# A change to a kernel

A Trainium2 kernel in Tile for eight cores. Each change is traced through the code before it is run; then its result is given, and at the end why.

## The inputs

From the reference program:

~~~python
kernel_name = 'mk_conv_seq_d1_conv_nhwc256_r4_6969c6'
~~~

The reference program's inputs, by name, type and shape, before any split over the cores:

~~~text
x: bfloat16 [16, 56, 56, 64]
L0_conv_mask_h: bfloat16 [8, 56, 56]
L0_conv_mask_w: bfloat16 [8, 56, 56]
L0_conv_pos_w: bfloat16 [3, 3, 1, 64]
L0_conv_pos_b: bfloat16 [64]
L0_conv_ln1_g: bfloat16 [64]
L0_conv_ln1_b: bfloat16 [64]
L0_conv_q_w: bfloat16 [64, 64]
L0_conv_q_b: bfloat16 [64]
L0_conv_k_w: bfloat16 [64, 64]
L0_conv_k_b: bfloat16 [64]
L0_conv_v_w: bfloat16 [64, 64]
L0_conv_v_b: bfloat16 [64]
L0_conv_lepe_w: bfloat16 [5, 5, 1, 64]
L0_conv_lepe_b: bfloat16 [64]
L0_conv_out_w: bfloat16 [64, 64]
L0_conv_out_b: bfloat16 [64]
L0_conv_ln2_g: bfloat16 [64]
L0_conv_ln2_b: bfloat16 [64]
L0_conv_fc1_w: bfloat16 [64, 256]
L0_conv_fc1_b: bfloat16 [256]
L0_conv_fc2_w: bfloat16 [256, 64]
L0_conv_fc2_b: bfloat16 [64]
~~~

## The kernel

This version passes the check below.

~~~python
import math
from concourse import mybir, bass
from concourse.bass_isa import ReduceOp
from concourse.libnrt import PhysicalAddress, get_dma_mask_from_physical, logical_to_physical_core_id
from concourse.kernels.custom_comms.operand import DstId, remote_transfer
AF = mybir.ActivationFunctionType
ALU = mybir.AluOpType
AX = mybir.AxisListType
BF = mybir.dt.bfloat16
F32 = mybir.dt.float32
I32 = mybir.dt.int32
H = 56
NH = 8
CH = 8
NCH = 7
TOK = CH * H
EPS = 1e-6
SCALE = 8 ** -0.5
RANKS = 8
LN_SAFE = 43.0
MASK_SAFE = 62.0
SHIFT = 24.0
VAR_SAFE = 53.0
NEG = -30000.0
def to_rank0(node_id_4, logical):
    phys = lambda lg: logical_to_physical_core_id(lg, node_id_4, trn_type="TRN2")
    me = logical % RANKS
    dst = phys(logical - me)
    masks = [get_dma_mask_from_physical(phys(logical - me + r), dst) for r in range(RANKS)]
    return me, dst, masks[me], sum(bin(m).count("1") for m in masks[1:])
def input_shard_spec():
    return {"x": (("core_a", "core_b", "hbm"), None, None, None)}
def kernel(tc, ins, outs):
    nc = tc.nc
    g = lambda n: ins["L0_conv_" + n][tuple(slice(None) for _ in ins["L0_conv_" + n].shape)]
    out = outs[0]
    mm = nc.tensor.matmul
    V = nc.vector
    S = nc.scalar
    P_ = nc.gpsimd
    E_ = mybir.EngineType
    with (
        tc.sbuf_pool(name="cst", bufs=1) as cst,
        tc.sbuf_pool(name="big", bufs=1) as big,
        tc.sbuf_pool(name="wk", bufs=2) as wk,
        tc.sbuf_pool(name="pp", bufs=4) as ppool,
    ):
        lgcm = tc.psum_pool(name="lg", bufs=2)
        lgp = lgcm.__enter__()
        apcm = tc.psum_pool(name="ap", bufs=4)
        msp = apcm.__enter__()
        mansched = tc.manual_schedule(engines={E_.PE, E_.Activation, E_.DVE})
        mansched.__enter__()
        xt = big.tile([112, 56, 64], BF, name="xt")
        xsrc = ins["x"][:, :, :, :].rearrange("b h w c -> (b h) w c")
        nc.sync.dma_start(out=xt[:, 0:28, :], in_=xsrc[:, 0:28, :])
        nc.sync.dma_start(out=xt[:, 28:56, :], in_=xsrc[:, 28:56, :])
        vrow = {}
        def ld(tile_, base, names, eng):
            r = 0
            for n in names:
                src = g(n)
                if n in ("pos_w", "lepe_w"):
                    src, cnt = src.rearrange("a b o c -> (a b o) c"), (9 if n == "pos_w" else 25)
                elif n == "fc1_b":
                    src, cnt = src.rearrange("(m f) -> m f", m=4), 4
                else:
                    src, cnt = src[None, :], 1
                eng.dma_start(out=tile_[r:r + cnt, 0, :], in_=src)
                vrow[n] = base + r
                r += cnt
        rows0 = cst.tile([10, 2, 64], BF, name="rows0")
        rows1 = cst.tile([5, 2, 64], BF, name="rows1")
        rows2 = cst.tile([34, 2, 64], BF, name="rows2")
        w64 = cst.tile([64, 3, 64], BF, name="w64")
        w64l = cst.tile([64, 5, 64], BF, name="w64l")
        mq = cst.tile([128, 8, 56], BF, name="mq")
        w2s = cst.tile([128, 2, 64], BF, name="w2s")
        ld(rows0, 0, ["pos_w", "pos_b"], S)
        S.preload_act_table_set("natural_log_exp_and_others")
        ld(rows1, 10, ["ln1_g", "ln1_b", "q_b", "k_b", "v_b"], S)
        ident = cst.tile([128, 128], BF, name="ident")
        V.memset(ident[:], 1.0)
        P_.affine_select(out=ident[:], in_=ident[:], compare_op=ALU.is_equal, fill=0.0, base=0,
                         pattern=[[-1, 128]], channel_multiplier=1)
        V.memset(mq[32:64], 0.0)
        V.memset(mq[96:128], 0.0)
        nc.sync.dma_start(out=mq[0:56], in_=g("mask_w").rearrange("n q k -> q n k"))
        nc.sync.dma_start(out=mq[64:120], in_=g("mask_h").rearrange("n q k -> q n k"))
        for i, n in enumerate(["q_w", "k_w", "v_w"]):
            nc.sync.dma_start(out=w64[:, i, :], in_=g(n)[:, :])
        ld(rows2, 15, ["lepe_w", "lepe_b", "out_b", "ln2_g", "ln2_b", "fc1_b", "fc2_b"], nc.sync)
        nc.sync.dma_start(out=w64l[:, 0, :], in_=g("out_w")[:, :])
        nc.sync.dma_start(out=w64l[:, 1:5, :], in_=g("fc1_w").rearrange("c (m f) -> c m f", m=4))
        nc.sync.dma_start(out=w2s[:], in_=g("fc2_w").rearrange("(m f) c -> f m c", m=2))
        hm = cst.tile([128, 4], F32, name="hm")
        P_.memset(hm[:], 1.0)
        for k in range(4):
            hv = hm[32 * k:32 * k + 32, :]
            P_.affine_select(out=hv, in_=hv, compare_op=ALU.is_ge, fill=0.0, base=0,
                             pattern=[[-8, 4]], channel_multiplier=1)
            P_.affine_select(out=hv, in_=hv, compare_op=ALU.is_ge, fill=0.0, base=7,
                             pattern=[[8, 4]], channel_multiplier=-1)
        bm = cst.tile([64, 8, 8], F32, name="bm")
        P_.memset(bm[:], 1.0)
        P_.affine_select(out=bm[:], in_=bm[:], compare_op=ALU.is_ge, fill=0.0, base=0,
                         pattern=[[-8, 8], [0, 8]], channel_multiplier=1)
        P_.affine_select(out=bm[:], in_=bm[:], compare_op=ALU.is_ge, fill=0.0, base=7,
                         pattern=[[8, 8], [0, 8]], channel_multiplier=-1)
        hmz = cst.tile([128, 4], F32, name="hmz")
        inr = cst.tile([128, 1], F32, name="inr")
        attcm = tc.sbuf_pool(name="att", bufs=1)
        att = attcm.__enter__()
        kt = att.tile([128, 64, 64], BF, name="kt")
        qe = att.tile([128, 4, 56, 56], BF, name="qe")
        eq = cst.tile([128, 8, 2, 64], BF, name="eq")
        dwl = cst.tile([128, 2, 3, 3, 128], BF, name="dwl")
        obd = cst.tile([128, 128], BF, name="obd")
        wo4 = cst.tile([128, 4, 2, 64], BF, name="wo4")
        f1 = cst.tile([128, 2, 128], BF, name="f1")
        xp = [big.tile([128, 58, 30], BF, name=f"xp{i}") for i in range(2)]
        vp = big.tile([128, 2, 2, 30, 30], BF, name="vp")
        vs = [att.tile([128, CH, 272], BF, name=f"vs{i}") for i in range(NCH)]
        for sl in (vp[:, :, :, 0:1, :], vp[:, :, :, 29:30, :], vp[:, :, :, 1:29, 0:1], vp[:, :, :, 1:29, 29:30]):
            P_.memset(sl, 0.0)
        P_.memset(kt[:, 0:56, 56:64], 0.0)
        P_.memset(kt[:, 56:64, :], 0.0)
        P_.memset(eq[:, :, :, 56:64], 0.0)
        P_.memset(vs[0][:].rearrange("p a b -> p (a b)").bitcast(F32), 0.0)
        P_.memset(dwl[:].rearrange("p a b c d -> p (a b c d)").bitcast(F32), 0.0)
        for t in vs[1:]:
            P_.memset(t[:].rearrange("p a b -> p (a b)").bitcast(F32), 0.0)
        P_.memset(obd[:], 0.0)
        P_.memset(wo4[:], 0.0)
        warm = msp.tile([128, 4, 128], F32, name="warm", tag="ms")
        def warmup(n):
            for k in range(n):
                mm(warm[:, k % 4], lhsT=ident[:], rhs=ident[:], start=True, stop=True)
        vec = cst.tile([128, 49], F32, name="vec")
        vecb = cst.tile([128, 49], BF, name="vecb")
        vc = lambda n, k=0: vec[:, vrow[n] + k:vrow[n] + k + 1]
        vcb = lambda n, k=0: vecb[:, vrow[n] + k:vrow[n] + k + 1]
        def vecprep(tile_, n, base, dup=True):
            if dup:
                V.tensor_copy(tile_[:, 1, :], tile_[:, 0, :])
            pv = msp.tile([128, 48], F32, name="pv", tag="ms")
            mm(pv[:, 0:n], lhsT=tile_[:], rhs=ident[0:n, 0:n], start=True, stop=True)
            V.tensor_copy(vec[:, base:base + n], pv[:, 0:n])
            V.tensor_copy(vecb[:, base:base + n], pv[:, 0:n])
        for t in xp:
            for sl in (t[:, 0:1, :], t[:, 57:58, :], t[:, 1:57, 0:1], t[:, 1:57, 29:30]):
                V.memset(sl, 0.0)
        dwp = cst.tile([128, 2, 2, 3, 64], BF, name="dwp")
        V.memset(dwp[:].rearrange("p a b c d -> p (a b c d)").bitcast(F32), 0.0)
        avg = cst.tile([128, 128], BF, name="avg")
        V.memset(avg[:], 0.0)
        V.memset(avg[0:64, 0:64], 1.0 / 64)
        V.memset(avg[64:128, 64:128], 1.0 / 64)
        od = cst.tile([128, 2, 2, 2, 8], BF, name="od")
        V.memset(od[:], 0.0)
        for n2 in range(2):
            V.memset(od[0:64, n2, 0, n2, :], 1.0)
            V.memset(od[64:128, n2, 1, n2, :], 1.0)
        ones = cst.tile([128, 1], BF, name="ones")
        V.memset(ones[:], 1.0)
        eps_t = cst.tile([128, 1], F32, name="eps_t")
        V.memset(eps_t[:], EPS)
        shift_t = cst.tile([128, 1], F32, name="shift_t")
        V.memset(shift_t[:], -SHIFT)
        qbd = cst.tile([128, 128], BF, name="qbd")
        kbd = cst.tile([128, 128], BF, name="kbd")
        rid = cst.tile([128, 2, 64], BF, name="rid")
        for t in (qbd, kbd, rid):
            V.memset(t[:], 0.0)
        iid = cst.tile([128, 64], BF, name="iid")
        V.tensor_tensor(iid[:], ident[:, 0:64], ident[:, 64:128], ALU.add)
        for p in range(2):
            V.tensor_copy(rid[64 * p:64 * p + 64, p, :], iid[64 * p:64 * p + 64, :])
        cen = cst.tile([128, 128], BF, name="cen")
        V.tensor_tensor(cen[:], ident[:], avg[:], ALU.subtract)
        id2 = cst.tile([64, 2, 64], BF, name="id2")
        V.tensor_copy(id2[:, 0, :], ident[0:64, 0:64])
        V.tensor_copy(id2[:, 1, :], ident[0:64, 0:64])
        identp = cst.tile([128, 4, 2, 16], BF, name="identp")
        V.tensor_copy(identp[:], ident[:].rearrange("p (i j r) -> p j i r", i=2, j=4))
        def diag(eng, dst, a, K, dx, base):
            hs = slice(64 * a, 64 * a + 64)
            src = vecb[hs, base:base + K * K].rearrange("p (y x) -> p y x", y=K)[:, :, dx:dx + 1]
            eng.tensor_tensor(dst, iid[hs].unsqueeze(1).to_broadcast([64, K, 64]),
                              src.to_broadcast([64, K, 64]), ALU.mult)
        def xpose(q):
            ps = msp.tile([128, 4, 2, 56], F32, name="ms", tag="ms")
            for k in range(4):
                w2 = 4 * q + k
                mm(ps[:, k], lhsT=xt[:, 2 * w2:2 * w2 + 2, :], rhs=ident[0:112, 0:112], start=True, stop=True)
            for i in range(2):
                o_ = xp[i][:, 1:57, 1 + 4 * q:5 + 4 * q].rearrange("p h w -> p w h")
                if i == 0 and q < 3:
                    V.tensor_copy(o_, ps[:, :, i, :])
                else:
                    S.copy(o_, ps[:, :, i, :])
        warmup(20)
        for q in range(3):
            xpose(q)
        vecprep(rows0, 10, 0)
        for q in range(3, 7):
            xpose(q)
        for p in range(2):
            for dx in range(3):
                wpos = p + dx - 1
                pair, a = wpos // 2, wpos % 2
                s = pair + 1 if p == 0 else pair
                diag(V, dwp[64 * a:64 * a + 64, p, s], a, 3, dx, vrow["pos_w"])
        wraw = cst.tile([128, 8, 64], BF, name="wraw")
        wgt = cst.tile([128, 7, 64], BF, name="wgt")
        vg = cst.tile([128, 64], BF, name="vg")
        fb = cst.tile([128, 8], F32, name="fb")
        fbv = cst.tile([128, 2], F32, name="fbv")
        def dense1():
            vecprep(rows1, 5, 10)
            pw = msp.tile([128, 192], F32, name="pw", tag="ms")
            mm(pw[:], lhsT=id2[:], rhs=w64[:], start=True, stop=True)
            V.tensor_copy(wraw[:, 0:3, :], pw[:].rearrange("p (a b) -> p a b", a=3))
            V.tensor_scalar(wgt[:, 0:3, :], wraw[:, 0:3, :], vc("ln1_g"), None, ALU.mult)
        def dense2():
            pwc = msp.tile([128, 3, 64], F32, name="pwc", tag="ms")
            mm(pwc[:], lhsT=cen[:], rhs=wgt[:, 0:3, :], start=True, stop=True)
            pb = msp.tile([128, 8], F32, name="pb", tag="ms")
            for i in range(2):
                hs = slice(64 * i, 64 * i + 64)
                for k in range(3):
                    mm(pb[hs, k:k + 1], lhsT=wraw[hs, k, :], rhs=vcb("ln1_b")[hs], start=True, stop=True)
            for i in range(2):
                hs = slice(64 * i, 64 * i + 64)
                V.tensor_copy(qbd[hs, hs], pwc[hs, 0, :])
                V.tensor_scalar(kbd[hs, hs], pwc[hs, 1, :], SCALE, None, ALU.mult)
            V.tensor_copy(vg[:], pwc[:, 2, :])
            V.tensor_tensor(fb[:, 0:3], pb[:, 0:3], vec[:, vrow["q_b"]:vrow["q_b"] + 3], ALU.add)
        mk = cst.tile([64, 64], BF, name="mk")
        pd = cst.tile([64, 64], F32, name="pd")
        sv = cst.tile([64, 3], F32, name="sv")
        q0 = cst.tile([64, 1], BF, name="q0")
        sb = cst.tile([64, 128], BF, name="sb")
        hb = cst.tile([64, 8], BF, name="hb")
        P_.tensor_copy(hb[:], bm[:, :, 0])
        def spread():
            ps = msp.tile([128, 2, 64], F32, name="gram", tag="ms")
            for k, w in enumerate((qbd, kbd)):
                mm(ps[0:64, k], lhsT=w[0:64, 0:64], rhs=w[0:64, 0:64], start=True, stop=True)
            P_.tensor_copy(q0[:], fb[0:64, 0:1])
            yield
            V.tensor_tensor(mk[:], ps[0:64, 1], bm[:].rearrange("p a b -> p (a b)"), ALU.mult)
            V.tensor_tensor(pd[:], ps[0:64, 0], mk[:], ALU.mult)
            V.tensor_reduce(sv[:, 0:1], pd[:], axis=AX.X, op=ALU.add)
            yield
            ps = msp.tile([128, 1], F32, name="gram2", tag="ms")
            mm(ps[0:64, :], lhsT=mk[:], rhs=q0[:], start=True, stop=True)
            V.tensor_copy(sv[:, 1:2], ps[0:64, :])
            P_.tensor_tensor(sv[:, 1:2], sv[:, 1:2], fb[0:64, 0:1], ALU.mult)
            P_.tensor_tensor(sv[:, 2:3], sv[:, 1:2], sv[:, 0:1], ALU.add)
            P_.tensor_copy(sb[:], sv[:, 2:3].to_broadcast([64, 128]))
            yield
            ps = msp.tile([128, 8], F32, name="gram3", tag="ms")
            mm(ps[:], lhsT=sb[:], rhs=hb[:], start=True, stop=True)
            V.tensor_reduce(inr[:], ps[:], axis=AX.X, op=ALU.max)
            P_.tensor_scalar(inr[:], inr[:], VAR_SAFE, None, ALU.is_le)
            P_.tensor_scalar(hmz[:], hm[:], inr[:, 0:1], None, ALU.mult)
            yield
        def dense3():
            wr = cst.tile([64, 2, 4, 32], BF, name="wr")
            rr1 = cst.tile([5, 2, 4, 32], BF, name="rr1")
            for t_, s_ in ((wr, wraw[0:64, 2, :]), (rr1, rows1[:, 0, :])):
                k = t_.shape[0]
                V.tensor_copy(t_[:], s_.rearrange("p (b c) -> p b c", b=2).unsqueeze(2).to_broadcast([k, 2, 4, 32]))
            pb = msp.tile([128, 2], F32, name="pb2", tag="ms")
            for b in range(2):
                o_ = pb[:, b:b + 1]
                mm(o_, lhsT=wr[:, b].rearrange("p q c -> p (q c)"), rhs=vcb("ln1_b")[0:64], start=True, stop=False)
                mm(o_, lhsT=rr1[:, b].rearrange("p q c -> p (q c)"), rhs=ident[0:5, 4:5], start=False, stop=True)
            V.tensor_copy(fbv[:], pb[:])
        mmax = cst.tile([128, 8], F32, name="mmax")
        mmin = cst.tile([128, 1], F32, name="mmin")
        safe = cst.tile([128, 224], BF, name="safe")
        P_.memset(safe[:], 1.0)
        msub = cst.tile([128, 8, 56], F32, name="msub")
        et = [cst.tile([128, 8, 56], BF, name=f"et{ax}") for ax in range(2)]
        def mask1():
            V.tensor_reduce(mmax[:], mq[:], axis=AX.X, op=ALU.max)
            V.tensor_tensor(msub[:], mq[:], mmax[:].unsqueeze(2).to_broadcast([128, 8, 56]), ALU.subtract)
            S.activation(eq[:, :, 0, 0:56], msub[:], AF.Exp, bias=shift_t[:])
            V.tensor_reduce(mmin[:], msub[:].rearrange("p n k -> p (n k)"), axis=AX.X, op=ALU.min)
            P_.tensor_copy(eq[:, :, 1, 0:56], eq[:, :, 0, 0:56])
        def mask2(ax):
            pe_ = msp.tile([128, 8, 56], F32, name="pe", tag="ms")
            hs = slice(64 * ax, 64 * ax + 56)
            for n in range(8):
                mm(pe_[:, n], lhsT=eq[hs, n], rhs=ident[hs, hs], start=True, stop=True)
            V.tensor_copy(et[ax][:], pe_[:])
        dense1()
        kvb = cst.tile([128, 1], BF, name="kvb")
        ob = cst.tile([128, 1], F32, name="ob")
        operm = cst.tile([128, 128], BF, name="operm")
        vl = cst.tile([128, 2, 26], F32, name="vl")
        vlb = cst.tile([128, 2, 26], BF, name="vlb")
        rl = cst.tile([26, 2, 4, 32], BF, name="rl")
        def rowdup():
            V.tensor_copy(rows2[:, 1, :], rows2[:, 0, :])
            V.tensor_copy(rl[:], rows2[0:26, 0, :].rearrange("p (b c) -> p b c", b=2).unsqueeze(2).to_broadcast([26, 2, 4, 32]))
        def late0():
            vecprep(rows2, 34, 15, dup=False)
            pv = msp.tile([128, 2, 26], F32, name="pv", tag="ms")
            for b in range(2):
                mm(pv[:, b], lhsT=rl[:, b].rearrange("p q c -> p (q c)"), rhs=ident[0:26, 0:26], start=True, stop=True)
            V.tensor_copy(vl[:], pv[:])
            V.tensor_copy(vlb[:], pv[:])
            P_.tensor_copy(id4[:], ident[0:64, 0:64].rearrange("p (b c) -> p b c", b=2).unsqueeze(2).to_broadcast([64, 2, 4, 32]))
            iq = cst.tile([128, 32], BF, name="iq")
            P_.tensor_tensor(iq[:], iid[:, 0:32], iid[:, 32:64], ALU.add)
            span = lambda d: (slice(0, 3), 0, 3) if d == 0 else (slice(0, 2), 1, 2) if d == 1 else (slice(1, 3), 1, 2)
            for b in range(2):
                for sub in range(16):
                    sy, sx, py, px = sub >> 3, sub >> 2 & 1, sub >> 1 & 1, sub & 1
                    q, o = 2 * sy + sx, 2 * py + px
                    (ys, k0, ny), (xs, j0, nx) = span(sy - py), span(sx - px)
                    hs = slice(32 * q, 32 * q + 32)
                    src = vlb[hs, b, 0:25].rearrange("p (y x) -> p y x", y=5)[:, k0::2, j0::2]
                    shp = [32, ny, nx, 32]
                    P_.tensor_tensor(dwl[hs, b, ys, xs, 32 * o:32 * o + 32],
                                     iq[hs].unsqueeze(1).unsqueeze(1).to_broadcast(shp),
                                     src.unsqueeze(3).to_broadcast(shp), ALU.mult)
        def late1():
            pw = ptp.tile([128, 320], F32, name="pw", tag="pt")
            mm(pw[:], lhsT=id2[:], rhs=w64l[:], start=True, stop=True)
            V.tensor_copy(wraw[:, 3:8, :], pw[:].rearrange("p (a b) -> p a b", a=5))
            V.tensor_scalar(wgt[:, 3:7, :], wraw[:, 4:8, :], vc("ln2_g"), None, ALU.mult)
        def late2():
            pwc = ptp.tile([128, 4, 64], F32, name="pwc", tag="pt")
            mm(pwc[:], lhsT=cen[:], rhs=wgt[:, 3:7, :], start=True, stop=True)
            V.tensor_copy(f1[:].rearrange("p m f -> p (m f)"), pwc[:].rearrange("p a b -> p (a b)"))
            for i in range(2):
                hs = slice(64 * i, 64 * i + 64)
                V.tensor_copy(obd[hs, hs], wraw[hs, 3, :])
        def late3():
            pb = ptp.tile([128, 2], F32, name="pb", tag="pt")
            for m in range(2):
                mm(pb[:, m:m + 1], lhsT=wraw[0:64, 4 + 2 * m:6 + 2 * m, :].rearrange("p a b -> p (a b)"),
                   rhs=vcb("ln2_b")[0:64], start=True, stop=True)
            r = vrow["fc1_b"]
            for h in range(2):
                hs = slice(64 * h, 64 * h + 64)
                V.tensor_tensor(fb[hs, 3:5], pb[hs, :], vec[hs, r + h:r + h + 3:2], ALU.add)
            V.tensor_copy(kvb[:], fb[:, 2:3])
        def late4():
            po = ptp.tile([128, 132], F32, name="po", tag="pt")
            mm(po[:, 0:1], lhsT=obd[:], rhs=kvb[:], start=True, stop=True)
            mm(po[:, 4:132], lhsT=identp[:], rhs=obd[:], start=True, stop=True)
            V.tensor_tensor(ob[:], po[:, 0:1], vc("out_b"), ALU.add)
            V.tensor_copy(operm[:], po[:, 4:132])
        id4 = cst.tile([64, 2, 4, 32], BF, name="id4")
        def late5():
            pw = ptp.tile([128, 2, 64], F32, name="pw4", tag="pt")
            for b in range(2):
                mm(pw[:, b], lhsT=id4[:, b].rearrange("p q c -> p (q c)"), rhs=w64l[:, 0, :], start=True, stop=True)
            for q in range(4):
                V.tensor_copy(wo4[32 * q:32 * q + 32, q], pw[32 * q:32 * q + 32])
        x1 = big.tile([128, 56, 56], BF, name="x1")
        vw = big.tile([128, 56, 56], BF, name="vw")
        x2 = big.tile([128, 56, 56], BF, name="x2")
        xh2 = big.tile([128, 56, 56], BF, name="xh2")
        st = {}
        def stats_c(src, key, pc=None):
            if pc is None:
                pc = msp.tile([128, TOK], F32, name="pc", tag="ms")[:]
            mm(pc, lhsT=cen[:], rhs=src, start=True, stop=True)
            def square():
                sq = wk.tile([128, TOK], BF, name="sq", bufs=4)
                S.activation(sq[:], pc, AF.Square)
                st["sq", key] = sq
            return square
        def stats_v(key, pvv=None):
            if pvv is None:
                pvv = msp.tile([128, TOK], F32, name="pvv", tag="ms")[:]
            mm(pvv, lhsT=avg[:], rhs=st["sq", key][:], start=True, stop=True)
            def rstd():
                lv = wk.tile([128, TOK], F32, name="lv")
                S.activation(lv[:], pvv, AF.Ln, bias=eps_t[:])
                rs = wk.tile([128, TOK], BF, name="rs", bufs=3)
                S.activation(rs[:], lv[:], AF.Exp, scale=-0.5)
                st["rs", key] = rs
            return rstd
        def newton(y, x):
            n = x.shape[-1]
            hx, t = (wk.tile([112, 32], F32, name=k)[:, 0:n] for k in ("nhx", "nt"))
            V.tensor_scalar(y.bitcast(I32), x.bitcast(I32), 1, None, ALU.logical_shift_right)
            V.tensor_scalar(y.bitcast(I32), y.bitcast(I32), -1, 0x5F3759DF, ALU.mult, ALU.add)
            V.tensor_scalar(hx, x, -0.5, None, ALU.mult)
            for _ in range(2):
                V.tensor_tensor(t, y, y, ALU.mult)
                V.tensor_tensor(t, t, hx, ALU.mult)
                V.scalar_tensor_tensor(y, t, 1.5, y, ALU.add, ALU.mult)
        def stats_n(cs):
            m = len(cs)
            pool_, tag = (ptp, "pt") if 3 in cs else (plp, "pl")
            nd = pool_.tile([128, 512], F32, name="var", tag=tag)
            for a, c in enumerate(cs):
                sq = st["sq", ("t", c)]
                for k in range(4):
                    x0 = 448 + 8 * a + 2 * k
                    mm(nd[0:112, x0:x0 + 2], lhsT=sq[:, 112 * k:112 * k + 112], rhs=avg[:, 0:128:64],
                       start=True, stop=True)
            def rstd():
                x = wk.tile([112, 32], F32, name="nx")[:, 0:8 * m]
                y = wk.tile([112, 32], F32, name="ny")[:, 0:8 * m]
                V.tensor_scalar(x, nd[0:112, 448:448 + 8 * m], EPS, None, ALU.add)
                newton(y, x)
                for a, c in enumerate(cs):
                    st["y", c] = y[:, 8 * a:8 * a + 8]
            return rstd
        def rb_n(c):
            st["rb", c] = wk.tile([112, 8, 64], BF, name="rb")
            V.tensor_copy(st["rb", c][:], st["y", c].unsqueeze(2).to_broadcast([112, 8, 64]))
        def apply_n(c, w=0):
            rb = st["rb", c]
            nd = ndp.tile([128, 512], F32, name="nd")
            warm_pe(w, nd[:, 0:TOK])
            for k in range(4):
                mm(nd[:, 112 * k:112 * k + 112], lhsT=rb[:, 2 * k:2 * k + 2].rearrange("p i c -> p (i c)"),
                   rhs=ident[0:112, 0:112], start=True, stop=True)
            return lambda: V.tensor_tensor(xh2[:, CH * c:CH * c + CH, :].rearrange("p w h -> p (w h)"), x2f(c),
                                           nd[:, 0:TOK], ALU.mult)
        x1f = lambda c: x1[:, CH * c:CH * c + CH, :].rearrange("p h w -> p (h w)")
        def a_conv(c, p):
            r0 = CH * c
            if p == 0:
                st["px", c] = msp.tile([128, 2, CH, 28], F32, name="px", tag="ms")
            px = st["px", c]
            mats = []
            for s in range(2):
                pair = s - 1 if p == 0 else s
                for dy in range(3):
                    mats.append((dwp[:, p, s, dy, :], dy, pair))
            mats.append((rid[:, p, :], 1, 0))
            for k, (wt, dy, pair) in enumerate(mats):
                for i in range(2):
                    mm(px[64 * i:64 * i + 64, p], lhsT=wt,
                       rhs=xp[i][:, r0 + dy:r0 + dy + CH, 1 + pair:29 + pair],
                       start=(k == 0), stop=(k == len(mats) - 1))
        def a_x1(c):
            x1v = x1[:, CH * c:CH * c + CH, :].rearrange("p h (w a) -> p a h w", a=2)
            V.tensor_scalar(x1v, st["px", c][:], vc("pos_b"), None, ALU.add)
        def a_norm(c):
            xh = wk.tile([128, CH, 56], BF, name="xh")
            V.tensor_tensor(xh[:].rearrange("p h w -> p (h w)"), x1f(c), st["rs", c][:], ALU.mult)
            st["xh", c] = xh
        def a_qk(c):
            r0 = CH * c
            xhf = st["xh", c][:].rearrange("p h w -> p (h w)")
            lg = lgp.tile([128, 2, 512], F32, name="lg")
            pq, pk = lg[:, 0, 0:TOK], lg[:, 1, 0:TOK]
            mm(pq, lhsT=qbd[:], rhs=xhf, start=True, stop=True)
            qb_ = wk.tile([128, CH, 56], BF, name="qb")
            st["qb", c] = qb_
            mm(pk, lhsT=kbd[:], rhs=xhf, start=True, stop=True)
            V.tensor_scalar(qb_[:].rearrange("p h w -> p (h w)"), pq, fb[:, 0:1], None, ALU.add)
            V.tensor_copy(kt[:, r0:r0 + CH, 0:56], pk.rearrange("p (h w) -> p h w", h=CH))
        def a_qe(c, ns, heads=hmz):
            for n in ns:
                V.tensor_scalar(qe[:, n, CH * c:CH * c + CH, :], st["qb", c][:], heads[:, n:n + 1], None, ALU.mult)
        def a_v1(c, pool_=None, tag="ms"):
            xh = st["xh", c]
            pv_ = (pool_ or msp).tile([128, CH, 64], F32, name="pv_", tag=tag)
            for rr in range(CH):
                for i in range(2):
                    hs = slice(64 * i, 64 * i + 64)
                    mm(pv_[64 * i:64 * i + 56, rr], lhsT=xh[hs, rr, :], rhs=vg[hs, :], start=True, stop=True)
            st["pv", c] = pv_
        def a_v2(c):
            xh = st["xh", c]
            lg = lgp.tile([128, 2, 512], F32, name="lg")
            pvp = lg[:, :, 0:224].rearrange("p i (b y x) -> p i b y x", b=2, y=4)
            for b in range(2):
                for q in range(4):
                    for i in range(2):
                        hs = slice(64 * i, 64 * i + 64)
                        mm(pvp[32 * q:32 * q + 32, i, b], lhsT=vg[hs, 32 * b:32 * b + 32],
                           rhs=xh[hs].rearrange("p (y a) (x e) -> p a e y x", a=2, e=2)[:, q // 2, q % 2],
                           start=True, stop=True)
            st["pvp", c] = pvp
        def a_vp(c):
            for b in range(2):
                S.activation(vp[:, :, b, 1 + 4 * c:5 + 4 * c, 1:29], st["pvp", c][:, :, b], AF.Identity, bias=fbv[:, b:b + 1])
        def vevac(vst, pv_, copy, imgs=(0, 1)):
            for i in imgs:
                hs = slice(64 * i, 64 * i + 56)
                o_ = vst[hs].rearrange("p r (n x) -> p r n x", n=2)[:, :, :, 0:128]
                o_ = o_.rearrange("p r n (j y) -> p r n j y", j=4)[:, :, :, :, 16 * i:16 * i + 8]
                copy(o_, pv_[hs].rearrange("p r (j n y) -> p r n j y", j=4, n=2))
        def qk(ax, r0):
            lg = lgp.tile([128, 2, 512], F32, name="lg")
            for rr in range(2):
                r = r0 + rr
                for hf in range(2):
                    for im in range(2):
                        ps_ = slice(64 * im + 32 * hf, 64 * im + 32 * hf + 32)
                        if ax == 0:
                            lhsT, rhs = kt[ps_, r, :], qe[ps_, :, r, :]
                        else:
                            lhsT, rhs = kt[ps_, :, r], qe[ps_, :, :, r]
                        mm(lg[64 * im:64 * im + 64, hf, 224 * rr:224 * rr + 224], lhsT=lhsT, rhs=rhs,
                           start=True, stop=True)
            return lg
        def logits(ax, r0, p2, pr):
            lg = qk(ax, r0)
            p1 = ppool.tile([128, 2, 448], BF, name="p1", bufs=4)
            S.activation(p1[:], lg[:, :, 0:448], AF.Exp)
            def mult():
                e = et[ax][:].rearrange("p (a n) q -> p a (n q)", a=2).unsqueeze(2).to_broadcast([128, 2, 2, 224])
                V.tensor_tensor(p2[:, :, 2 * pr:2 * pr + 2, :], p1[:].rearrange("p a (r x) -> p a r x", r=2), e, ALU.mult)
            return mult
        def av(p2, vst, row, nd):
            for rr in range(4):
                for n2 in range(2):
                    for j in range(4):
                        x0 = 56 * (2 * (j % 2) + n2)
                        mm(nd[32 * j:32 * j + 32, 0, rr, :],
                           lhsT=vst[:, row + rr, 128 * n2 + 32 * j:128 * n2 + 32 * j + 32],
                           rhs=p2[:, j // 2, rr, x0:x0 + 56], start=(n2 == 0), stop=(n2 == 1))
            for n2 in range(2):
                for j in range(4):
                    x0 = 56 * (2 * (j % 2) + n2)
                    mm(nd[32 * j:32 * j + 32, 1, :, :], lhsT=od[:, n2],
                       rhs=p2[:, j // 2, :, x0:x0 + 56], start=(n2 == 0), stop=(n2 == 1))
        def norm1(nd, ls):
            S.activation(ls, nd[:, 1].rearrange("p r q -> p (r q)"), AF.Ln)
            return ls
        def track(ls):
            u = wk.tile([128, 224], F32, name="u")
            P_.tensor_tensor(u[:], ls, ls, ALU.mult)
            v = wk.tile([128, 224], BF, name="v")
            P_.tensor_scalar(v[:], u[:], LN_SAFE * LN_SAFE, None, ALU.is_le)
            P_.tensor_tensor(safe[:], safe[:], v[:], ALU.mult)
        def norm2(nd, ls, dst):
            rr_ = wk.tile([128, 4, 56], F32, name="rr")
            S.activation(rr_[:].rearrange("p r q -> p (r q)"), ls, AF.Exp, scale=-1.0)
            V.tensor_tensor(dst, nd[:, 0], rr_[:], ALU.mult)
        def lepe_steps(pool_, tag, u):
            i, b, hf = u & 1, u >> 1 & 1, u >> 2
            pl = pool_.tile([128, 14, 28], F32, name="pl", tag=tag)
            for k in range(9):
                by, bx = divmod(k, 3)
                mm(pl[:], lhsT=dwl[:, b, by, bx], rhs=vp[:, i, b, by + 14 * hf:by + 14 * hf + 14, bx:bx + 28],
                   start=(k == 0), stop=(k == 8))
                if k == 8:
                    V.tensor_scalar(lep[:, i, b, :, 14 * hf:14 * hf + 14].rearrange("p x y -> p y x"),
                                    pl[:], vl[:, b, 25:26], None, ALU.add)
                yield k
        units = list(range(8))
        def filling():
            while units:
                yield from lepe_steps(plp, "pl", units.pop(0))
                if st.get("hphase"):
                    yield None
        filler = filling()
        def fill(n):
            for _ in range(n):
                if next(filler, None) is None and n < 1000:
                    return
        identv = ident[:].rearrange("p (j i r) -> p i j r", j=4, i=2)
        def h_v(c):
            pt = ptp.tile([128, CH, 64], F32, name="pt", tag="pt")
            for k in range(CH):
                w = CH * c + k
                for i in range(2):
                    mm(pt[64 * i:64 * i + 56, k], lhsT=vw[:, w, :], rhs=identv[:, i], start=True, stop=True)
            st["pt", c] = pt
        ot = big.tile([128, 56, 56], BF, name="ot")
        x2f = lambda c: x2[:, CH * c:CH * c + CH, :].rearrange("p w h -> p (w h)")
        def t1a(c):
            w0 = CH * c
            pool_, tag = (ptp, "pt") if c == 3 else (plp, "pl")
            pp_ = pool_.tile([128, CH, 56], F32, name="pp_", tag=tag)
            mm(pp_[:], lhsT=operm[:], rhs=ot[:, w0:w0 + CH, :], start=True, stop=False)
            ppv = pp_[:].rearrange("p (x e) (y a) -> p a e x y", e=2, a=2)
            for b in range(2):
                for q in range(4):
                    for i in range(2):
                        mm(ppv[64 * i:64 * i + 64, q // 2, q % 2], lhsT=wo4[:, q, b, :],
                           rhs=lep[:, i, b, 4 * c:4 * c + 4, :], start=False, stop=(b == 1 and q == 3))
            def residual():
                V.scalar_tensor_tensor(x2[:, w0:w0 + CH, :], pp_[:], ob[:, 0:1],
                                       x1[:, :, w0:w0 + CH].rearrange("p h w -> p w h"), ALU.add, ALU.add)
            return residual
        def t1d(c):
            V.tensor_tensor(xh2[:, CH * c:CH * c + CH, :].rearrange("p w h -> p (w h)"), x2f(c), st["rs", ("t", c)][:], ALU.mult)
        lep = big.tile([128, 2, 2, 28, 28], BF, name="lep")
        NG = 2 * NCH
        p2s = {}
        def do_logits(n):
            g, pr = divmod(n, 2)
            ax, m = divmod(g, NG)
            if pr == 0:
                p2s[g] = ppool.tile([128, 2, 4, 224], BF, name="p2", bufs=5)
            return logits(ax, 4 * m + 2 * pr, p2s[g], pr)
        for t in range(NCH):
            c, b, z = t, t - 1, t - 2
            a_conv(c, 0)
            a_conv(c, 1)
            if b >= 0:
                stats_v(b)()
            a_x1(c)
            if t in (1, 2):
                next(spr)
            if z >= 0:
                a_qk(z)
                a_v1(z)
            sq_ = stats_c(x1f(c), c)
            sq_()
            if z >= 0:
                a_v2(z)
                a_vp(z)
            if b >= 0:
                a_norm(b)
            if z >= 0:
                a_qe(z, range(4))
                vevac(vs[z], st["pv", z], S.copy)
            if t == 0:
                dense2()
                spr = spread()
                next(spr)
            if t == 1:
                next(spr)
            if t == 1:
                dense3()
                rowdup()
                mask1()
            if t == 2:
                late0()
            if t in (3, 4):
                mask2(t - 3)
        b, z = NCH - 1, NCH - 2
        tail = (k for u in (units.pop(0), units.pop(0)) for k in lepe_steps(msp, "ms", u))
        steps = lambda n: [next(tail) for _ in range(n)]
        stats_v(b)()
        a_qk(z)
        a_v1(z)
        a_v2(z)
        steps(5)
        a_vp(z)
        m0 = do_logits(0)
        a_norm(b)
        steps(4)
        a_qe(z, range(4))
        a_qk(b)
        m0()
        a_v1(b)
        vevac(vs[z], st["pv", z], S.copy)
        m1 = do_logits(1)
        a_v2(b)
        a_vp(b)
        a_qe(b, (0, 1))
        m1()
        steps(3)
        m2 = do_logits(2)
        steps(3)
        vevac(vs[b], st["pv", b], S.copy)
        a_qe(b, (2, 3))
        m2()
        m3 = do_logits(3)
        steps(3)
        m3()
        apcm.__exit__(None, None, None)
        ndcm = tc.psum_pool(name="nd", bufs=2, reuse_waits="tile")
        ndp = ndcm.__enter__()
        plcm = tc.psum_pool(name="pl", bufs=1, reuse_waits="tile")
        plp = plcm.__enter__()
        ptcm = tc.psum_pool(name="pt", bufs=1, reuse_waits="tile")
        ptp = ptcm.__enter__()
        nds = {}
        def do_av(g):
            nds[g] = ndp.tile([128, 512], F32, name="nd")[:, 0:448].rearrange("p (a r q) -> p a r q", a=2, r=4)
            av(p2s.pop(g), vs[g % NG // 2], 4 * (g % 2), nds[g])
        def do_norm1(g):
            nds[g] = nds[g], norm1(nds[g], wk.tile([128, 224], F32, name="ls", bufs=4)[:])
            track(nds[g][1])
        def normdst(g):
            ax, m = divmod(g, NG)
            return vw[:, :, 4 * m:4 * m + 4].rearrange("p w h -> p h w") if ax == 0 else ot[:, 4 * m:4 * m + 4, :]
        def do_norm2(g):
            norm2(*nds.pop(g), normdst(g))
        def rnorm(g):
            nd = nds.pop(g)
            rr_ = wk.tile([128, 4, 56], F32, name="rr")
            V.reciprocal(rr_[:], nd[:, 1])
            V.tensor_tensor(normdst(g), nd[:, 0], rr_[:], ALU.mult)
            for op, lim in ((ALU.is_le, LN_SAFE), (ALU.is_ge, -LN_SAFE)):
                v = wk.tile([128, 224], BF, name="v")
                P_.tensor_scalar(v[:], rr_[:].rearrange("p r q -> p (r q)"), math.exp(lim), None, op)
                P_.tensor_tensor(safe[:], safe[:], v[:], ALU.mult)
        def t1step(t):
            if 0 <= t - 2:
                t1d(t - 2)
            lg = lgp.tile([128, 2, 512], F32, name="lg")
            acts = [stats_c(x2f(t), ("t", t), lg[:, 0, 0:TOK])]
            if 0 <= t - 1:
                acts.append(stats_v(("t", t - 1), lg[:, 1, 0:TOK]))
            for f in acts:
                f()
        def t1sq(c):
            pool_, tag = (ptp, "pt") if c == 4 else (plp, "pl")
            return stats_c(x2f(c), ("t", c), pool_.tile([128, TOK], F32, name="pc", tag=tag)[:])
        def warm_pe(n, dst=None):
            if dst is None:
                dst = ptp.tile([128, TOK], F32, name="warm", tag="pt")[:]
            for _ in range(n):
                mm(dst, lhsT=ident[:], rhs=x2f(0), start=True, stop=True)
        outv = out[:, :, :, :].rearrange("b h w c -> h b (w c)")
        def open_late():
            st["latecm"] = tc.sbuf_pool(name="late", bufs=1, reuse_waits="tile")
            late = st["late"] = st["latecm"].__enter__()
            st["res"] = [late.tile([112, 2, 4, 64], BF, name=f"res{c}") for c in range(NCH)]
            st["ev"] = [late.tile([112, RANKS - 1, 512], BF, name=f"ev{c}") for c in range(NCH)]
        def fc1(c, m):
            if m == 0:
                st["gl", c] = st["late"].tile([128, 2, 2, TOK], BF, name="gl", bufs=2)
            lg = lgp.tile([128, 2, 512], F32, name="lg")
            for i in range(2):
                hs = slice(64 * i, 64 * i + 64)
                mm(lg[:, i, 0:TOK], lhsT=f1[hs, m, :], rhs=xh2[hs, CH * c:CH * c + CH, :], start=True, stop=True)
            return lambda: S.activation(st["gl", c][:, m], lg[:, :, 0:TOK], AF.Gelu, bias=fb[:, 3 + m:4 + m])
        def fc2(c, w=0):
            gl = st["gl", c]
            pr = ndp.tile([128, 512], F32, name="nd")[:, 0:448]
            warm_pe(w, pr)
            pr = pr.rearrange("p (k a h) -> p k a h", k=4, a=2)
            perm = lambda ap: ap.rearrange("p (a k) h -> p k a h", a=2)
            for m in range(3):
                for i in range(2):
                    o_ = pr[64 * i:64 * i + 64]
                    if m < 2:
                        mm(o_, lhsT=w2s[:, m, :], rhs=perm(gl[:, m, i, :].rearrange("p (w h) -> p w h", w=CH)),
                           start=(m == 0), stop=False)
                    else:
                        mm(o_, lhsT=ident[:, 64 * i:64 * i + 64], rhs=perm(x2[:, CH * c:CH * c + CH, :]),
                           start=False, stop=True)
            def bias():
                rc = st["rc", c] = st["late"].tile([128, 4, 2, 56], BF, name="rc", bufs=2)
                V.tensor_scalar(rc[:], pr, vc("fc2_b"), None, ALU.add)
            return bias
        def fin(c):
            rc = st["rc", c]
            pT = ptp.tile([128, 4, 128], F32, name="pT", tag="pt")
            for k in range(4):
                mm(pT[0:112, k], lhsT=rc[:, k].rearrange("p a h -> p (a h)"), rhs=ident[:], start=True, stop=True)
            return lambda: S.copy(st["res"][c][:].rearrange("p b k c -> p k b c"),
                   pT[0:112].rearrange("p k (b c) -> p k b c", b=2))
        def send(cc, c):
            res, ev = st["res"][c], st["ev"][c]
            for arm in tc.SwitchCoreId([E_.Pool, E_.SP], n=256):
                me, dst, mask, total = to_rank0(arm.node_id_4 & 1, arm.logical % 128)
                x0 = 64 * CH * c
                if me == 0:
                    for a in range(2):
                        nc.gpsimd.dma_start(out=outv[:, 0:2, x0 + 256 * a:x0 + 256 * a + 256],
                                          in_=res[56 * a:56 * a + 56].rearrange("p b k c -> p b (k c)"))
                    cc.wait_inc(cc.sems[c], total, acquire=[ev[:]])
                    for a in range(2):
                        nc.sync.dma_start(out=outv[:, 2:2 * RANKS, x0 + 256 * a:x0 + 256 * a + 256],
                                          in_=ev[56 * a:56 * a + 56].rearrange("p r (b x) -> p (r b) x", b=2))
                else:
                    pa = PhysicalAddress.from_phys(dst)
                    cc.remote_dma_fused([remote_transfer(
                        dst_ids=[DstId(rid=arm.pa.rid, pnc=pa.pnc)], dma_engine_mask=mask,
                        remote_sem=cc.sems[c].sem, src=res[:].rearrange("p b k c -> p (b k c)"), dst=ev[:, me - 1, :])])
        sched = {}
        N2 = 4 * NG
        NT2 = N2 + 3
        for a in range(2 * NG):
            n0 = 2 * a + 3 if a < NG else min(2 * a + 8, N2 + a - 2 * NG + 4)
            d1, d2 = (1, 2) if n0 < N2 else (1, 1)
            for d, f in ((0, do_av), (d1, do_norm1), (d2, do_norm2)):
                if a < 2 * NG - 2 or d == 0:
                    sched.setdefault(n0 + d, []).append((f, a))
        A = (N2 - 3, N2 - 1, N2, N2 + 1, N2 + 2)
        for t in range(4):
            sched.setdefault(A[t] + 1, []).append((t1step, t))
        for c, n0 in enumerate(A):
            sched.setdefault(n0, []).append((lambda c: t1a(c)(), c))
        for c in range(NCH):
            n0 = min(2 * (NG + 2 * c + 2) + 1, N2 - 1)
            sched.setdefault(n0, []).append((h_v, c))
            for i in range(2):
                sched.setdefault(n0 + i, []).append((lambda c, i=i: vevac(vs[c], st["pt", c], V.tensor_copy, (i,)), c))
        for k, f in enumerate((late1, late2, late3, late4, late5)):
            sched.setdefault(10 + 3 * k, []).append((lambda _, f=f: f(), 0))
        for n in range(3, NT2):
            for k in (n,) if 4 <= n < N2 - 3 else (n, n + 1) if n == N2 - 3 else (n + 1,) if n == N2 - 2 else ():
                do_logits(k)()
            if n == N2 - 5:
                fill(1000)
            for f, a in sched.get(n, ()):
                f(a)
            if n == 2 * NG:
                st["hphase"] = True
            if n < 2 * NG and n % 2 == 0 or n >= 2 * NG and n % 2 == 1 and n != 2 * NG + 5 or n == 2 * NG + 2:
                fill(3)
        attcm.__exit__(None, None, None)
        open_late()
        fl = cst.tile([128, 1], F32, name="fl")
        fls = cst.tile([128, RANKS], F32, name="fls")
        amin = cst.tile([128, 1], F32, name="amin")
        flag = cst.tile([1, 1], I32, name="flag")
        def my_flag():
            V.tensor_reduce(amin[:], safe[:], axis=AX.X, op=ALU.min)
            V.scalar_tensor_tensor(fl[:], mmin[:], -MASK_SAFE, amin[:], ALU.is_ge, ALU.mult)
            V.tensor_tensor(fl[:], fl[:], inr[:], ALU.mult)
        def all_flags():
            fb_ = cst.tile([128, 1], BF, name="fb_")
            V.tensor_reduce(fb_[:], fls[:], axis=AX.X, op=ALU.min)
            cnt = ptp.tile([128, 1], F32, name="cnt", tag="pt")
            mm(cnt[0:1, :], lhsT=fb_[:], rhs=ones[:], start=True, stop=True)
            V.tensor_copy(flag[:], cnt[0:1, :])
        with tc.collective(replica_groups=[list(range(RANKS))], shared_outs=[t[:] for t in st["ev"]] + [fls[:]],
                           sems=NCH + 1) as cc:
            snd = lambda c: send(cc, c)
            do_av(2 * NG - 1)
            rnorm(2 * NG - 2)
            t1sq(4)()
            for m in range(2):
                fc1(0, m)()
            t1a(5)()
            t1d(2)
            rnorm(2 * NG - 1)
            warm_pe(4)
            t1sq(5)()
            for m in range(2):
                fc1(1, m)()
            rstd34 = stats_n((3, 4))
            fc2(0)()
            rstd34()
            res6 = t1a(6)
            gl2 = [fc1(2, 0)]
            fin(0)()
            snd(0)
            gl2.append(fc1(2, 1))
            for f in gl2:
                f()
            fc2(1)()
            res6()
            rb_n(3)
            fin(1)()
            snd(1)
            t1sq(6)()
            apply_n(3)()
            rb_n(4)
            rc2 = fc2(2)
            gl3 = [fc1(3, m) for m in range(2)]
            rc2()
            gl3[0]()
            fin(2)()
            snd(2)
            gl3[1]()
            apply_n(4)()
            rstd56 = stats_n((5, 6))
            for m in range(2):
                fc1(4, m)()
            rc3 = fc2(3)
            rstd56()
            rb_n(5)
            rb_n(6)
            xh5 = apply_n(5, 3)
            rc3()
            xh5()
            fin(3)()
            snd(3)
            for m in range(2):
                fc1(5, m)()
            rc4 = fc2(4)
            xh6 = apply_n(6)
            rc4()
            xh6()
            fin(4)()
            snd(4)
            for m in range(2):
                fc1(6, m)()
            my_flag()
            cc.remote_dma_broadcast_einops(fls[:], fl[:], remote_sem=cc.sems[NCH], repeat="R p f -> S p (R f)")
            fc2(5, 2)()
            fin(5)()
            snd(5)
            fc2(6, 3)()
            fin(6)()
            snd(6)
            cc.wait_inc(cc.sems[NCH], 16, acquire=[fls[:]])
            all_flags()
        st["latecm"].__exit__(None, None, None)
        nsafe = nc.values_load(flag[0:1, 0:1], min_val=0, max_val=128)
        with tc.If(nsafe < 128):
            attcm = tc.sbuf_pool(name="att2", bufs=1)
            att = attcm.__enter__()
            kt = att.tile([128, 64, 64], BF, name="kt")
            qe = att.tile([128, 4, 56, 56], BF, name="qe")
            vs = [att.tile([128, CH, 272], BF, name=f"vs{i}") for i in range(NCH)]
            V.memset(kt[:], 0.0)
            for t in vs:
                P_.memset(t[:].rearrange("p a b -> p (a b)").bitcast(F32), 0.0)
            mt = [att.tile([128, 8, 56], F32, name=f"mt{ax}") for ax in range(2)]
            md = att.tile([128, 8, 2, 64], BF, name="md")
            V.memset(md[:, :, :, 56:64], NEG)
            for a in range(2):
                V.tensor_copy(md[:, :, a, 0:56], mq[:])
            for ax in range(2):
                hs = slice(64 * ax, 64 * ax + 56)
                pm = plp.tile([128, 8, 56], F32, name="pm", tag="pl")
                for n in range(8):
                    mm(pm[:, n], lhsT=md[hs, n], rhs=ident[hs, hs], start=True, stop=True)
                V.tensor_copy(mt[ax][:], pm[:])
            for c in range(NCH):
                stats_c(x1f(c), c, plp.tile([128, TOK], F32, name="pc", tag="pl")[:])()
                stats_v(c, plp.tile([128, TOK], F32, name="pvv", tag="pl")[:])()
                a_norm(c)
                a_qk(c)
                a_qe(c, range(4), hm)
                a_v1(c, ptp, "pt")
                vevac(vs[c], st["pv", c], V.tensor_copy)
            for g in range(2 * NG):
                ax, m = divmod(g, NG)
                if ax and m % 2 == 0:
                    h_v(m // 2)
                    vevac(vs[m // 2], st["pt", m // 2], V.tensor_copy)
                p2 = ppool.tile([128, 2, 4, 224], BF, name="p2", bufs=5)
                for pr in range(2):
                    lg = qk(ax, 4 * m + 2 * pr)
                    z = att.tile([128, 2, 448], F32, name="z")
                    for hf in range(2):
                        V.tensor_tensor(z[:, hf].rearrange("p (r x) -> p r x", r=2),
                                        lg[:, hf, 0:448].rearrange("p (r x) -> p r x", r=2),
                                        mt[ax][:, 4 * hf:4 * hf + 4].rearrange("p n q -> p (n q)")
                                        .unsqueeze(1).to_broadcast([128, 2, 224]), ALU.add)
                    for hf in range(2):
                        for i in range(2):
                            hs, ho = slice(64 * i, 64 * i + 64), slice(64 - 64 * i, 128 - 64 * i)
                            zi = att.tile([128, 448], F32, name="zi")
                            zm = att.tile([128, 448], F32, name="zm")
                            V.tensor_copy(zi[hs], z[hs, hf])
                            V.memset(zi[ho], NEG)
                            P_.partition_all_reduce(zm[:], zi[:], 128, ReduceOp.max)
                            V.tensor_tensor(z[hs, hf], z[hs, hf], zm[hs], ALU.subtract)
                    S.activation(p2[:, :, 2 * pr:2 * pr + 2, :], z[:].rearrange("p a (r x) -> p a r x", r=2), AF.Exp)
                p2s[g] = p2
                do_av(g)
                nds[g] = nds[g], norm1(nds[g], wk.tile([128, 224], F32, name="ls", bufs=4)[:])
                do_norm2(g)
            for c in range(NCH):
                t1a(c)()
                stats_c(x2f(c), ("t", c), plp.tile([128, TOK], F32, name="pc", tag="pl")[:])()
                stats_v(("t", c), plp.tile([128, TOK], F32, name="pvv", tag="pl")[:])()
                t1d(c)
            attcm.__exit__(None, None, None)
            open_late()
            with tc.collective(replica_groups=[list(range(RANKS))], shared_outs=[t[:] for t in st["ev"]], sems=NCH) as cc:
                cc.wait_entry_barrier(synchronizes=[t[:] for t in st["ev"]])
                for c in range(NCH):
                    for m in range(2):
                        fc1(c, m)()
                    fc2(c)()
                    fin(c)()
                    send(cc, c)
            st["latecm"].__exit__(None, None, None)
        ptcm.__exit__(None, None, None)
        plcm.__exit__(None, None, None)
        ndcm.__exit__(None, None, None)
        mansched.__exit__(None, None, None)
        lgcm.__exit__(None, None, None)
~~~

## The check

Each version is built for the chip and then run in the instruction-level simulator with its race detector on. The run must end, and the outputs must be finite and agree with the reference within bounds. A version can fail by a data race, a semaphore race, a deadlock, NaN or inf, wrong values, a read of memory that it has not written, or a refusal by the build. The simulator fills memory that was never written with NaN and refuses most reads of bytes that still belong to an earlier tile. Tile gives a tile its slot at its first write; tiles of one tag take their slots in the order in which the code first writes them, while other ready work may be reordered; a deadlock over slots is found when the kernel is built.

## Change 1, to the kernel above

~~~diff
--- before.py
+++ after.py
@@ -786,7 +786,7 @@
         for c, n0 in enumerate(A):
             sched.setdefault(n0, []).append((lambda c: t1a(c)(), c))
         for c in range(NCH):
-            n0 = min(2 * (NG + 2 * c + 2) + 1, N2 - 1)
+            n0 = min(2 * (NG + 2 * c + 2) + 1, N2 + 2 * c - 15)
             sched.setdefault(n0, []).append((h_v, c))
             for i in range(2):
                 sched.setdefault(n0 + i, []).append((lambda c, i=i: vevac(vs[c], st["pt", c], V.tensor_copy, (i,)), c))
~~~

### Trace

1. The diff has one hunk. In the loop over `c` that fills `sched`, the cap on `n0` changes from `N2 - 1` to `N2 + 2 * c - 15`. This moves `h_v(c)` and the two `vevac` calls. They touch `vw` (read), PSUM pool `ptp` tag "pt" (`bufs=1`) and `vs[c]` (written). No shape, semaphore or collective changes.

2. The numbers: `NG = 14`, `N2 = 56`, `NT2 = 59`. The uncapped term is 33 + 4c: 33, 37, 41, 45, 49, 53, 57. The old cap of 55 gives 33, 37, 41, 45, 49, 53, 55. The new cap is 41 + 2c: 41, 43, 45, 47, 49, 51, 53, so the result is 33, 37, 41, 45, 49, 51, 53. Only c=5 (53 to 51) and c=6 (55 to 53) move, each two steps earlier. `vevac` runs at 51 and 52 for c=5, and at 53 and 54 for c=6.

3. Is `vw` complete when c=5 and c=6 read it earlier? `h_v` reads `vw[:, w, :]`, that is, every row h of its columns, so it needs all 14 groups with ax=0. `normdst` writes `vw[:, :, 4 * m:4 * m + 4]` for a < 14. For those, `n0 = 2 * a + 3` with `d2 = 2`, so the last (a=13) is written by `do_norm2` at 31. 31 is before 33, hence before 51 too. Groups with ax=1 write `ot`, not `vw`.

4. Does the earlier `vevac` overwrite ax=0 values of `vs[5]` or `vs[6]` still needed? `do_av(g)` reads `vs[g % NG // 2]`. `vs[5]` serves g=10, 11 at 23 and 25; `vs[6]` serves g=12, 13 at 27 and 29. The next uses are the groups with ax=1: g=24, 25 and g=26, 27. All ax=0 reads are written into the program 20 or more steps earlier, and Tile tracks the write-after-read between PE and DVE.

5. Are the ax=1 reads still after the writes? For a ≥ 14, `n0 = min(2a + 8, a + 32)`: a=22 at 52, a=23 at 54, a=24 at 56, a=25 at 57, a=26 at 58. a=27 falls at 59, outside `range(3, NT2)`, and is called by hand as `do_av(2 * NG - 1)`. `vs[4]` is refilled at 49 and 50, before 52. `vs[5]` is done at 52, before 56; `vs[6]` is done at 54, before 58. The margins grow.

6. The single "pt" slot: can a new tile be asked for while an older one still has a reader ahead in program order? That could hang, since PE, Activation and DVE are manually scheduled. c=4 allocates at 49 with its last reader at 50. c=5 allocates at 51, last reader 52. c=6 allocates at 53, last reader 54. The `late1`..`late5` tiles are at 10, 13, 16, 19 and 22. `t1a(3)` takes "pt" at A[3] = 57, and `t1sq(4)`, `warm_pe` and `fin` come after the loop. No lifetimes interleave.

7. Order inside one step: at 53 the list holds the norm entries, then `t1a(0)`, then `h_v(6)`, then `vevac(6, (0,))`, because the `A` loop appends first. `h_v` is appended before its `vevac`, so `st["pt", c]` exists. `t1a(0)` uses tag "pl" rather than "pt". At 51, `fill(1000)` runs before `sched` but finds none of the "pl" units left to drain; those units touch `dwl`, `vp` and `lep` only. The callbacks receive `c` as their argument `a`, so no late binding arises.

8. Could the shift disturb the "lg" or "nd" rings? `h_v` and `vevac` allocate neither; the sequence of `lgp` and `ndp` tiles is unchanged. On PE, `h_v(5)` waits for a DVE copy issued at 50, whose own inputs come from `h_v(4)` at 49; that copy and everything ahead of it on DVE are written before `h_v(5)`, so no cycle forms.

9. PSUM collisions: the Trainium skill has two engines on one bank and quadrant raise an error. The PE write for c=6 and the DVE read for c=5 share the "pt" bank, but the slot hand-over makes the PE wait for the readers of the tile before it.

10. Weighing: nothing found fails. The riskiest new access is the `vevac` into `vs[6]` at 53 and 54; its old readers close at `n0 = 2 * a + 3` = 29 and its new reader opens at 58. The change only moves two refills earlier, so a pass is forecast.

Verdict before the run: it passes the check (chance of passing: 96 in 100).

### Result

The version passed the check.

## Why change 1 passed

A near version deadlocked:

~~~text
concourse.bass_interp.DeadlockException: Deadlock detected!
Tile pp__3469 (needed by I-3470, InstMatmult from kernel.py::582) is waiting for a slot of tag 'pt' of pool 'pt' (bufs=1); all of that tag's slots are held by pt_3390.
If the tiles on a line above must be live at the same time, raise bufs= for their tag or give some of them another tag.
Core 0, ins I-3471, InstMatmult from kernel.py::587 deadlocked waiting for instruction I-3470, InstMatmult from kernel.py::582 to start in instruction I-3471
Core 0, ins I-3472, InstMatmult from kernel.py::587 deadlocked waiting for instruction I-3471, InstMatmult from kernel.py::587 to start in instruction I-3472
[cut]
~~~

From that version to this one:

~~~diff
--- before.py
+++ after.py
@@ -787,5 +787,5 @@
             sched.setdefault(n0, []).append((lambda c: t1a(c)(), c))
         for c in range(NCH):
-            n0 = min(2 * (NG + 2 * c + 2) + 1, N2)
+            n0 = min(2 * (NG + 2 * c + 2) + 1, N2 + 2 * c - 15)
             sched.setdefault(n0, []).append((h_v, c))
             for i in range(2):
~~~

The place most easily broken is the single "pt" slot of `ptp` (`bufs=1`). `h_v(c)` fills it and the two `vevac` calls at `n0` and `n0 + 1` read it. `t1a(3)` wants it at A[3] = N2 + 1 = 57. In a step's list the `t1a` entries precede `vevac`, because the `A` loop appends first.

With the cap `N2`, c=6 had n0 = min(57, 56) = 56, so its second `vevac` fell at 57, behind `t1a(3)`. The message shows that: `pp__3469`, the tile of `t1a`, waits for tag 'pt' held by `pt_3390`. Only `h_v` names a tile `pt`, and `h_v(6)` is the last user of the tag written before `t1a(3)`, so the holder is its tile. Under `tc.manual_schedule`, DVE keeps the written order, so the residual of `t1a(3)` stands ahead of the read that would free the slot, and that residual needs the blocked matmul.

With `N2 + 2 * c - 15`, c=5 runs at 51 and 52, and c=6 at 53 and 54. Both reads are written before 57, and c=5's last read precedes c=6's first write. The cap `N2 - 1` of the earlier kernel also sufficed: 55 and 56. The data bound holds too: `vw` is complete at 31, and `do_av` reads `vs[5]` from 56 and `vs[6]` from 58. The rule, a slot is free only after its tile's last access (for `pt_3390` its last reader), fits the code and the message.

On a chip. No chip run of this version is shown, and a pass in the simulator leaves that open.

The trace in hindsight. The forecast was right. Step 6 decided it: it lists the last reader of c=6 at 54 and `t1a(3)` on "pt" at 57, the pair that deadlocked in the near version. Steps 3 to 5 recount correctly: 31 for `vw`; 23 to 29 for the old `vs` reads; 56 and 58 for the new ones.

Step 7 is false in "touch `dwl`, `vp` and `lep` only": `lepe_steps` also reads `vl[:, b, 25:26]`. `vl` is not written by the moved calls, so its conclusion stands.

Step 10 names the write into `vs[6]` as riskiest; the near run shows the narrow margin was the "pt" slot. The pass leaves no doubt over slots for this version.

To carry over. When a cap moves a scheduled fill and its split reads, list every user of the one-slot tag by step and by position within the step. Check that the last read is written before the next tile's first write on the manually ordered engines.
